# A change to a kernel

A Trainium2 kernel in raw Bass. Each change is traced through the code before it is run; then its result is given, and at the end why.

## The inputs

From the reference program:

~~~python
kernel_name = 'mk_pixart_seq_d4_seqx_r8_2be6e0'
~~~

The reference program's inputs, by name, type and shape:

~~~text
x: float32 [8, 56, 128]
ctx_1024: float32 [8, 1500, 128]
cond_1024: float32 [8, 128]
L0_xcond_Wq: float32 [128, 128]
L0_xcond_bq: float32 [128]
L0_xcond_Wkv: float32 [128, 256]
L0_xcond_bkv: float32 [256]
L0_xcond_Wp: float32 [128, 128]
L0_xcond_bp: float32 [128]
L0_xcond_Wss_q: float32 [128, 256]
L0_xcond_bss_q: float32 [256]
L0_xcond_Wss_kv: float32 [128, 256]
L0_xcond_bss_kv: float32 [256]
L1_xcond_ln_gamma: float32 [128]
L1_xcond_ln_beta: float32 [128]
L1_xcond_Wq: float32 [128, 128]
L1_xcond_Wk: float32 [128, 128]
L1_xcond_Wv: float32 [128, 128]
L1_xcond_router_W: float32 [384, 3]
L1_xcond_router_b: float32 [3]
L1_xcond_e_w1: float32 [3, 384, 256]
L1_xcond_e_b1: float32 [3, 256]
L1_xcond_e_w2: float32 [3, 256, 128]
L1_xcond_e_b2: float32 [3, 128]
L1_xcond_gate_w1: float32 [384, 128]
L1_xcond_gate_b1: float32 [128]
L1_xcond_gate_w2: float32 [128, 128]
L1_xcond_gate_b2: float32 [128]
L1_xcond_out_w: float32 [128, 128]
L1_xcond_out_b: float32 [128]
L2_xcond_W_mod: float32 [128, 768]
L2_xcond_b_mod: float32 [768]
L2_xcond_W_qkv: float32 [128, 384]
L2_xcond_b_qkv: float32 [384]
L2_xcond_W_proj: float32 [128, 128]
L2_xcond_b_proj: float32 [128]
L2_xcond_W_qc: float32 [128, 128]
L2_xcond_b_qc: float32 [128]
L2_xcond_W_kvc: float32 [128, 256]
L2_xcond_b_kvc: float32 [256]
L2_xcond_W_cproj: float32 [128, 128]
L2_xcond_b_cproj: float32 [128]
L2_xcond_W_mlp1: float32 [128, 512]
L2_xcond_b_mlp1: float32 [512]
L2_xcond_W_mlp2: float32 [512, 128]
L2_xcond_b_mlp2: float32 [128]
L3_xcond_adaln_w: float32 [128, 768]
L3_xcond_adaln_b: float32 [768]
L3_xcond_qkv_w: float32 [128, 384]
L3_xcond_qkv_b: float32 [384]
L3_xcond_sa_proj_w: float32 [128, 128]
L3_xcond_sa_proj_b: float32 [128]
L3_xcond_q_w: float32 [128, 128]
L3_xcond_q_b: float32 [128]
L3_xcond_kv_w: float32 [128, 256]
L3_xcond_kv_b: float32 [256]
L3_xcond_ca_proj_w: float32 [128, 128]
L3_xcond_ca_proj_b: float32 [128]
L3_xcond_fc1_w: float32 [128, 512]
L3_xcond_fc1_b: float32 [512]
L3_xcond_fc2_w: float32 [512, 128]
L3_xcond_fc2_b: float32 [128]
~~~

## The kernel

This version passes the check below. Parts that the changes do not touch are left out, as marked.

~~~python
from contextlib import ExitStack
import concourse.bass as bass
import numpy as np
from concourse import mybir
F32 = mybir.dt.float32
F32R = mybir.dt.float32r
BF16 = mybir.dt.bfloat16
ALU = mybir.AluOpType
ACT = mybir.ActivationFunctionType
AX = mybir.AxisListType
B, LQ, D = 8, 56, 128
S = 1500
NH, HD = 16, 8
NT = B * LQ
NC = 12
CK = S // NC
KB = 500
NJ = S // KB
CJ = KB // CK
HQ = NH * LQ
HALF = HQ // 2
# ... lines 22 to 26 left out
OW = HD + 1
# ... lines 28 to 30 left out
E_N = 3
RING = 3
# ... lines 33 to 88 left out
class Ticks:
    def __init__(self, sem, names):
        assert len(set(names)) == len(names), [n for n in names if names.count(n) > 1]
        self.sem, self.names, self.at = sem, names, 0
    def done(self, ins, name):
        assert self.names[self.at] == name, (self.names[self.at], name)
        self.at += 1
        return ins.then_inc(self.sem, 1)
    def after(self, name):
        return self.names.index(name) + 1
class Periods:
    def __init__(self, sem, steps):
        self.sem, self.names, self.leads = sem, [n for n, _ in steps], [d for _, d in steps]
# ... lines 102 to 111 left out
    def done(self, ins, name):
# ... lines 113 to 120 left out
        return ins.then_inc(self.sem, step)
# ... lines 122 to 126 left out
    def after(self, name, n):
        return n * len(self.names) + self.place(name, 0)
def wait_steps(eng, n, *steps):
    last = {}
    for plan, name, d in steps:
        last[plan] = max(last.get(plan, -9999), plan.place(name, d))
# ... lines 133 to 148 left out
def pixart_program(nc, ctx_nat, ctx_T, x_T, cond_T, weights, vectors, consts, out):
    ctx = ExitStack()
    with ctx:
        def sb(name, shape, dt=F32):
            return ctx.enter_context(nc.sbuf_tensor(name, shape, dt))
        def pb(name, shape):
            return ctx.enter_context(nc.psum_tensor(name, shape, F32))
        def sem(name):
            return ctx.enter_context(nc.semaphore(name))
# ... lines 158 to 161 left out
        cond_sb = sb("cond_sb", [D, B])
        cond_t = sb("cond_t", [D, B])
# ... lines 164 to 170 stand in the diff
        norm_all = sb("norm_all", [CK, B, 2, NC])
        norm_now = sb("norm_now", [CK, 2, NC])
        hat_sb = sb("hat_sb", [CK, NC, D])
        ctxT_sb = sb("ctxT_sb", [D, S])
        key_sb = sb("key_sb", [D, S])
        keyr_sb = sb("keyr_sb", [D, S], F32R)
        part_sb = sb("part_sb", [D, 3, S], BF16)
        qpart_sb = sb("qpart_sb", [D, 3, NT], BF16)
        kstack = sb("kstack", [D, 2, PAIRS, S], BF16)
# ... lines 180 to 188 left out
        val_sb = sb("val_sb", [CK, 2, NC, len(GROUPS) * GW])
        qblkr = sb("qblkr", [D, 2, HQ], F32R)
        prob_sb = sb("prob_sb", [D, 2, HQ])
        max_sb = sb("max_sb", [D, NG, NJ])
# ... lines 193 to 205 left out
        ring_ps = pb("ring_ps", [D, RING, 512])
# ... lines 207 to 210 left out
        def vec(name, j=0, half=False):
# ... lines 212 to 232 left out
        rw_sb = ctxT_sb[:, 0:9 * D].rearrange("p (e m) -> p e m", m=D)
# ... lines 234 to 238 left out
        def stack_queries(sp, ready, stacked):
            for part in range(3):
                ready(sp, part)
                for slot, (_, qpart) in enumerate(SLOTS):
# ... lines 243 to 247 left out
        def stack_keys(sp, src, part, u, cols, stacked):
            for slot, (kpart, _) in enumerate(SLOTS):
# ... lines 250 to 252 left out
        class Heads:
            def __init__(self, tag, wkey, wval, bkey, bval, hat, modulated=False):
                self.tag, self.wkey, self.wval, self.bkey, self.bval = tag, wkey, wval, bkey, bval
                self.hat, self.modulated = hat, modulated
                J = range(NJ)
# ... lines 258 to 273 stand in the diff
                LEAD = {"S": 0, "P": 0, "E": 0, "O": -1, "s": -1, "n": -1}
                def lead(n):
                    return 1 if n in ("norm", "shift0", "shift1") else LEAD.get(n[0], 1)
# ... lines 277 to 284 left out
                for eng, order in self.orders.items():
                    for which in (False, True):
# ... lines 287 to 293 stand in the diff
                self.reader = {}
                for j in J:
                    self.reader |= {f"T{j}": ("act", f"T{j}"), f"K{j}": ("act", f"K{j}"), f"V{j}": ("act", f"V{j}")}
                for m in mm:
# ... lines 298 to 306 stand in the diff
                plan = self.at(eng, name)[0]
                return plan.sem, plan.after(name, n)
            def done(self, eng, ins, name):
                self.at(eng, name)[0].done(ins, name)
            def ring_read(self, name):
                bank, lead = self.bank[name], self.lead(name)
                last = self.users.get(bank)
                self.users[bank] = (name, lead)
                if last is None:
                    return []
                return [self.at(*self.reader[last[0]], last[1] - lead)]
            def run(self, which, eng, engine, emit, prev, cur, nxt):
                batches = {-1: prev, 0: cur, 1: nxt}
# ... lines 320 to 328 left out
                for name in self.orders[eng]:
                    if self.at(eng, name)[0] in plans and batches[self.lead(name)]:
                        emit(name, batches[self.lead(name)], prev, cur, nxt)
                for plan in plans:
                    plan.end()
            def pe_step(self, pe):
                def emit(name, batch, prev, cur, nxt):
                    n, u, half = batch
                    free = self.ring_read(name) if name in self.bank else []
                    ps = ring_ps[:, self.bank[name], :] if name in self.bank else None
                    if name[0] == "T":
                        wait_steps(pe, n, *([self.at("dve", "hatB")] if name == "T0" else []), *free)
                        j = int(name[1:])
                        for c in range(CJ):
                            last = pe.transpose(ps[:, c * CK:(c + 1) * CK], hat_sb[:, j * CJ + c, :],
                                                ident[0:CK, 0:CK])
# ... lines 345 to 360 stand in the diff
                        for i in range(4):
                            last = pe.transpose(ps[0:2, i * D:(i + 1) * D], maxparts[:, i + (3 if name == "MTb" else 0), :],
                                                ident)
                    elif name[0] == "M":
                        j, g = (int(t) for t in name[1:].split("."))
                        wait_steps(pe, n, *([self.at("act", f"kr{j}"), self.at("pool", "qr")] if g == 0 else []),
                                   *free)
                        last = pe.matmul(ps[:, 0:KB], qblkr[:, u, g * 128:(g + 1) * 128],
                                         keyr_sb[:, j * KB:(j + 1) * KB], start=True, stop=True)
                    elif name[0] == "S":
                        c = int(name[1:])
                        need = [self.at("dve", "shift0"), self.at("act", "shift1")] if c == 0 else []
                        if c >= 2:
                            need.append(self.at("act", f"E{c - 2}"))
                        elif prev:
                            need.append(self.at("act", f"E{NC - 2 + c}", -1))
                        wait_steps(pe, n, *need)
                        if c == 0:
                            pe.wait_ge(self.stacked[u], K_REPLICA * (half + 1))
                            pe.wait_ge(self.qstacked, Q_REPLICA)
                        for p in range(PAIRS):
                            at = (p % 4) * 2 * LQ
                            last = pe.matmul(score_ps[0:CK, c % 2, p // 4, at:at + 2 * LQ],
                                             kstack[:, u, p, c * CK:(c + 1) * CK],
                                             qstack[:, :, p, bass.ds(n * LQ, LQ)], start=True, stop=True)
                    elif name[0] == "P":
                        c = int(name[2:])
                        wait_steps(pe, n, self.at("act", f"E{c}"), *([self.at("act", "V2")] if c == 0 else []),
                                   *([self.at("dve", "O", -1)] if c == 0 and prev else []))
                        for g, (h0, nh) in enumerate(GROUPS):
                            q = g % 4
                            at = 0 if g < 4 else 3 * LQ
                            last = pe.matmul(oacc_ps[q * GW:(q + 1) * GW, at:at + nh * LQ],
                                             val_sb[0:CK, u, c, g * GW:(g + 1) * GW],
                                             prob_sb[0:CK, c % 2, h0 * LQ:(h0 + nh) * LQ],
                                             start=(c == 0 and g < 4), stop=(c == NC - 1), skip_group_check=True)
                    elif name == "OT":
# ... lines 398 to 410 left out
            def act_step(self, act):
                def emit(name, batch, prev, cur, nxt):
                    n, u, half = batch
                    ps = ring_ps[:, self.bank[name], :] if name in self.bank else None
                    if name[0] == "T":
# ... lines 416 to 419 left out
                        if self.modulated:
                            ins = act.activation(dst, src, ACT.Identity,
                                                 bias=mod_sb[:, MOD["L0.shift_kv"], bass.ds(n, 1)],
                                                 scale=mod_sb[:, MOD["L0.scale_kv"], bass.ds(n, 1)])
                        else:
                            ins = act.copy(dst, src)
                    elif name[0] in "kK":
                        j = int(name[-1])
                        cols, src = slice(j * KB, (j + 1) * KB), ring_ps[:, self.bank[f"K{j}"], 0:KB]
                        if name[0:2] == "kr":
                            act.wait_ge(*self.after("pe", f"K{j}", n))
                            dst = keyr_sb[:, cols]
                        elif name[0:2] == "k0":
                            if j == 0 and cur:
                                act.wait_ge(self.stacked[1 - u], K_REPLICA * (half + 1 if u else half))
                                wait_steps(act, n, self.at("pool", f"k2.{NJ - 1}", -1))
# ... lines 436 to 438 left out
                        ins = act.activation(dst, src, ACT.Identity, bias=self.bkey)
                    elif name[0] == "V":
                        j = int(name[1:])
                        act.wait_ge(*self.after("pe", name, n))
                        src = ps[0:CK, :].rearrange("p (c k) -> p c k", c=CJ)
                        dst = val_sb[0:CK, u, j * CJ:(j + 1) * CJ, :].rearrange("p c (g k) -> p c g k", k=GW)
                        act.copy(dst[:, :, 0:4, 0:24], src[:, :, 0:96].rearrange("p c (g k) -> p c g k", k=24))
                        ins = act.copy(dst[:, :, 4:6, 0:16], src[:, :, 96:128].rearrange("p c (g k) -> p c g k", k=16))
                    elif name[0] == "E":
                        c = int(name[1:])
                        need = [self.at("pe", f"S{c}")]
                        if c < 2 and prev:
                            need.append(self.at("pe", f"PV{NC - 2 + c}", -1))
                        elif c >= 2:
                            need.append(self.at("pe", f"PV{c - 2}"))
                        wait_steps(act, n, *need)
                        dst = prob_sb[0:CK, c % 2, :].rearrange("p (h q) -> p h q", h=2)
                        ins = act.activation(dst, score_ps[0:CK, c % 2, :, 0:HALF], ACT.Exp)
                    else:
                        act.wait_ge(*self.after("pe", "MTb", n))
                        settle(act)
                        ins = act.copy(*self.shift(1, n))
                    self.done("act", ins, name)
                return emit
            def shift(self, half, n):
                rows = ring_ps[0:2, self.bank[("MTa", "MTb")[half]], :][:, (0, 64)[half]:(0, 64)[half] + HALF]
                return (qstack[SHIFT_ROW:SHIFT_ROW + 2, :, 4 * half:4 * half + 4, bass.ds(n * LQ, LQ)]
                        .rearrange("r e p q -> r p e q"), rows.rearrange("r (p e q) -> r p e q", e=2, q=LQ))
            def dve_step(self, dve):
                def view(base, off, dims):
                    return bass.AP(tensor=base.tensor, offset=base.offset + off, ap=[list(base.ap[0])] + dims)
                def emit(name, batch, prev, cur, nxt):
                    n, u, half = batch
                    ps_ot = ring_ps[0:LQ, self.bank["OT"], :]
                    if name == "norm":
                        ins = dve.tensor_copy(norm_now[:, :, :], norm_all[:, n, :, :])
                    elif name[0:3] == "hat":
                        if name == "hatA":
                            dve.wait_ge(*self.after("dve", "norm", n))
                            dve.wait_ge(self.nat_loaded[u], 16 * (half + 1))
# ... lines 479 to 485 stand in the diff
                        dve.wait_ge(*self.after("pe", name, n))
                        ins = dve.tensor_reduce(max_sb[:, g, j:j + 1], ring_ps[:, self.bank[name], 0:KB], AX.X, ALU.max)
                    elif name == "maxall":
                        dve.wait_ge(*self.after("dve", self.mm[-1], n))
                        ins = dve.tensor_reduce(max1[:, :], max_sb[:, :, :], AX.X, ALU.max)
                    elif name == "maxb":
                        dve.wait_ge(*self.after("dve", "maxall", n))
                        ins = dve.tensor_scalar(maxb[:, :], max1[:, :], -1.0, None, ALU.mult)
                    elif name == "part0":
                        dve.wait_ge(*self.after("dve", "maxb", n))
                        ins = dve.tensor_copy(maxparts[:, :, 0], maxb[:, :])
                    elif name == "part1":
                        ins = dve.scalar_tensor_tensor(maxparts[:, :, 1], max1[:, :], -1.0, maxb[:, :],
                                                       ALU.mult, ALU.subtract)
                    elif name == "shift0":
                        dve.wait_ge(*self.after("pe", "MTa", n))
                        ins = dve.tensor_copy(*self.shift(0, n))
                    elif name == "O":
                        dve.wait_ge(*self.after("pe", f"PV{NC - 1}", n))
                        dve.tensor_copy(o_sb[:, 0:3 * LQ], oacc_ps[:, 0:3 * LQ])
                        ins = dve.tensor_copy(o_sb[0:64, 3 * LQ:5 * LQ], oacc_ps[0:64, 3 * LQ:5 * LQ])
                    elif name == "sum0":
                        dve.wait_ge(*self.after("pe", "OT", n))
                        ins = dve.reciprocal(view(osum_r[:, :], 0, [[1, 3], [3, 4]]),
                                             view(ps_ot, ONE, [[128, 3], [GW, 4]]))
                    elif name == "sum1":
                        ins = dve.reciprocal(view(osum_r[:, :], 12, [[1, 2], [2, 2]]),
                                             view(ps_ot, 384 + ONE, [[64, 2], [GW, 2]]))
                    elif name == "norm0":
                        dve.wait_ge(*self.after("dve", "sum1", n))
                        ins = dve.tensor_tensor(view(on_sb[:, :], 0, [[8, 3], [24, 4], [1, 8]]),
                                                view(ps_ot, 0, [[136, 3], [GW, 4], [1, 8]]),
                                                view(osum_r[:, :], 0, [[1, 3], [3, 4], [0, 8]]), ALU.mult)
                    elif name == "norm1":
                        ins = dve.tensor_tensor(view(on_sb[:, :], 96, [[8, 2], [16, 2], [1, 8]]),
                                                view(ps_ot, 384, [[72, 2], [GW, 2], [1, 8]]),
                                                view(osum_r[:, :], 12, [[1, 2], [2, 2], [0, 8]]), ALU.mult)
                    elif name == "OTT":
                        dve.wait_ge(*self.after("pe", "OTT", n))
                        ins = dve.tensor_scalar(by_batch(o_t)[:, n, :], ring_ps[:, self.bank["OTT"], 0:LQ], self.bval,
                                                None, ALU.add)
                    self.done("dve", ins, name)
                return emit
            def pool_step(self, pool):
                def emit(name, batch, prev, cur, nxt):
                    n, u, half = batch
                    if name == "qr":
                        if cur:
                            pool.wait_ge(*self.after("pe", self.mm[-1], cur[0]))
                        q3 = qblkr[:, u, :].rearrange("p (h q) -> p h q", h=NH)
                        ins = pool.tensor_tensor(q3, by_batch(q_t)[:, n, :].unsqueeze(1).broadcast_to([D, NH, LQ]),
                                                 const_sb[:, C_HEAD:C_HEAD + NH].unsqueeze(2)
                                                 .broadcast_to([D, NH, LQ]), ALU.mult)
                    else:
                        j = int(name[-1])
                        cols = slice(j * KB, (j + 1) * KB)
                        rest = key_sb[:, cols]
                        if name[0] == "r":
                            pool.wait_ge(*self.after("act", f"K{j}", n))
                            ins = pool.tensor_tensor(rest, rest, part_sb[:, 0, cols], ALU.subtract)
                        elif name[1] == "1":
                            pool.wait_ge(*self.after("pool", f"rest{j}", n))
                            settle(pool)
                            ins = pool.tensor_copy(part_sb[:, 1, cols], rest)
                        else:
                            pool.wait_ge(*self.after("pool", f"k1.{j}", n))
                            ins = pool.tensor_tensor(part_sb[:, 2, cols], rest, part_sb[:, 1, cols], ALU.subtract)
                    self.done("pool", ins, name)
# ... lines 554 to 556 left out
            def first_context(self, eng, engine):
                self.run("context", eng, engine, self.emitter(eng)(engine), None, None, (0, 0, 0))
            def first_queries(self, eng, engine):
                self.run("queries", eng, engine, self.emitter(eng)(engine), None, None, (0, 0, 0))
            def later(self, eng, engine):
# ... lines 562 to 574 stand in the diff
                stack_keys(sp, part_sb, 0, u, slice(0, S), self.stacked[u])
                sp.wait_ge(*self.after("pool", f"k1.{NJ - 1}", n))
# ... lines 577 to 591 stand in the diff
                    self.sync_batch(sp, (2 * j + 1, 1, j), (2 * j + 2, 0, j + 1))
                    self.sync_batch(sp, (2 * j + 2, 0, j + 1), (2 * j + 3, 1, j + 1))
                self.sync_batch(sp, (B - 3, 1, B // 2 - 2), (B - 2, 0, B // 2 - 1))
                self.sync_batch(sp, (B - 2, 0, B // 2 - 1), (B - 1, 1, B // 2 - 1))
        class Own:
            def __init__(self, tag, wval, bval):
                self.wval, self.bval = wval, bval
                names = ("values_made", "values_in", "max_scores", "maxima", "max_parts", "shifts_turned", "shifts_in",
# ... lines 600 to 606 stand in the diff
                    last = pe.matmul(score_ps[0:LQ, 0, b // 4, (b % 4) * D:(b % 4 + 1) * D], by_batch(xh_t)[:, b, :],
                                     self.wval, start=True, stop=True)
                last.then_inc(s["values_made"], 1)
# ... lines 610 to 633 left out
                def pair(i, more):
# ... lines 635 to 644 left out
                            scores(2 * i + 2 + r, r)
                    pe.wait_ge(s["normed"], i + 2)
                    pe.wait_ge(s["finished"], i + 1)
# ... lines 648 to 659 stand in the diff
                    act.copy(own_val[:, 4 * i:4 * i + 4, :, 0:HD],
                             score_ps[0:LQ, 0, i, :].rearrange("p (b h k) -> p b h k", b=4, k=HD))\
                        .then_inc(s["values_in"], 1)
# ... lines 663 to 668 stand in the diff
                        act.wait_ge(s["attended"], 2 * i + r + 1)
                        act.activation(prob_sb[0:LQ, r, :].rearrange("p (h q) -> p h q", h=2),
                                       score_ps[0:LQ, r, :, 0:HALF], ACT.Exp).then_inc(s["probs"], 1)
            def vector(self, dve):
# ... lines 673 to 684 left out
                with dve.Fori(0, B // 2) as i:
                    dve.wait_ge(s["attended"], 2 * i + 4)
                    ps = oacc_ps[0:LQ, 0:2 * NH * OW].rearrange("q (r h k) -> q r h k", r=2, k=OW)
                    dve.reciprocal(own_rec[:, :, :], ps[:, :, :, HD]).then_inc(s["sums"], 1)
                    dve.wait_ge(s["sums"], i + 1)
                    dve.tensor_tensor(own_out[:, :, :].rearrange("q r (h k) -> q r h k", k=HD), ps[:, :, :, 0:HD],
# ... lines 691 to 710 left out
            def sync_shifts(self, sp):
                s = self.s
                sp.wait_ge(s["shifts_in"], 1)
# ... lines 714 to 716 left out
        class Evidence:
            def __init__(self):
                self.pe = Periods(sem("ev_pe_done"), [("S", 1), ("PT0", 0), ("PT1", 0), ("U", 0), ("UT", 0)])
                self.act = Periods(sem("ev_act_done"), [("E", 1)])
# ... lines 721 to 723 left out
                self.loaded = sem("ev_contextT_loaded")
                self.nat_loaded = [sem(f"ev_context_loaded{u}") for u in range(2)]
                self.bank = {"PT0": 0, "PT1": 1, "U": 2, "UT": 0}
            def probs(self, u):
                return (prob_flat if u else key_sb[:, :])[0:LQ, 0:S]
            def scores(self):
                return score_ps[0:LQ, :, :, :].rearrange("p a b c -> p (a b) c")[:, 0:NJ, 0:KB]
            def tensor(self, pe, before):
                P, A, V, G = self.pe, self.act, self.dve, self.pool
                before(pe)
                def body(cur, nxt):
                    P.start(pe, {0: cur, 1: nxt})
                    if nxt:
                        n, u, half = nxt
                        pe.wait_ge(self.loaded, 16 * (n + 1))
                        pe.wait_ge(G.sem, G.after("q", n))
                        if cur:
                            pe.wait_ge(A.sem, A.after("E", n - 1))
                        for j in range(NJ):
                            last = pe.matmul(self.scores()[:, j, :], xslice[:, u, :],
                                             ctxT_sb[:, j * KB:(j + 1) * KB], start=True, stop=True)
                        P.done(last, "S")
                    if cur:
                        n, u, half = cur
                        pe.wait_ge(A.sem, A.after("E", n))
                        for i in range(2):
                            pe.wait_ge(V.sem, V.after(("UT", "PT1")[i], n - 1))
                            settle(pe)
                            for c in range(6):
                                k0 = (6 * i + c) * CK
                                last = pe.transpose(ring_ps[0:CK, self.bank[f"PT{i}"], c * LQ:(c + 1) * LQ],
                                                    self.probs(u)[:, k0:k0 + CK], ident[0:LQ, 0:LQ])
                            P.done(last, f"PT{i}")
                        pe.wait_ge(V.sem, V.after("PT1", n))
# ... lines 758 to 764 stand in the diff
                        P.done(pe.transpose(ring_ps[:, self.bank["UT"], 0:LQ], on_sb[:, :], ident[0:LQ, 0:LQ]), "UT")
                    P.end()
                periods(pe, body)
            def scalar(self, act):
                P, A, V = self.pe, self.act, self.dve
                def body(cur, nxt):
                    A.start(act, {0: cur, 1: nxt})
                    if nxt:
                        n, u, half = nxt
                        act.wait_ge(V.sem, V.after("max", n))
                        if cur:
                            act.wait_ge(V.sem, V.after("U", cur[0] - 1))
                        A.done(act.activation(self.probs(u).rearrange("p (j k) -> p j k", j=NJ), self.scores(),
                                              ACT.Exp, bias=s_max[:, u, :], accum_out=s_sum[:, u, :]), "E")
                    A.end()
                periods(act, body)
            def vector(self, dve):
                P, A, V = self.pe, self.act, self.dve
                def body(cur, nxt):
                    V.start(dve, {0: cur, 1: nxt})
                    if nxt:
                        n, u, half = nxt
                        dve.wait_ge(P.sem, P.after("S", n))
                        V.done(dve.tensor_reduce(s_max[:, u, :], self.scores(), AX.XY, ALU.max, negate=True), "max")
                    if cur:
                        n, u, half = cur
                        for i in range(2):
                            dve.wait_ge(P.sem, P.after(f"PT{i}", n))
                            src = ring_ps[0:CK, self.bank[f"PT{i}"], 0:6 * LQ].rearrange("p (c q) -> p c q", q=LQ)
                            V.done(dve.tensor_copy(hat_sb[:, 6 * i:6 * i + 6, 0:LQ], src), f"PT{i}")
                        dve.wait_ge(A.sem, A.after("E", n))
                        V.done(dve.reciprocal(s_rec[:, :], s_sum[:, u, :]), "rec")
                        dve.wait_ge(V.sem, V.after("rec", n))
                        dve.wait_ge(P.sem, P.after("U", n))
                        V.done(dve.tensor_scalar(on_sb[:, :], ring_ps[0:LQ, self.bank["U"], 0:D], s_rec[:, 0:1], None,
                                                 ALU.mult), "U")
                        dve.wait_ge(P.sem, P.after("UT", n))
                        V.done(dve.tensor_copy(by_batch(o_t)[:, n, :], ring_ps[:, self.bank["UT"], 0:LQ]), "UT")
                    V.end()
                periods(dve, body)
            def gpsimd(self, pool, before):
                P, G = self.pe, self.pool
                before(pool)
                def body(cur, nxt):
                    G.start(pool, {0: cur, 1: nxt})
                    if nxt:
                        n, u, half = nxt
                        if cur:
                            pool.wait_ge(P.sem, P.after("S", cur[0]))
# ... lines 814 to 816 left out
                periods(pool, body)
            def sync(self, sp):
# ... lines 819 to 825 stand in the diff
                    n, u, half = nxt
                    sp.wait_ge(P.sem, P.after("S", n))
# ... lines 828 to 834 stand in the diff
                self.pe = Ticks(sem(f"{tag}_pe_done"), [p[0] for p in products])
                self.act = Ticks(sem(f"{tag}_act_done"), curves)
                self.dve = Ticks(sem(f"{tag}_dve_done"), values)
                self.products = products
            def ps(self, name):
                return ring_ps[:, self.pe.names.index(name) % RING, 0:NT]
            def product(self, pe, name, pairs, out=None):
                i = self.pe.names.index(name)
                if i >= RING:
                    _, reader, step = self.products[i - RING]
                    plan = self.act if reader == "act" else self.dve
                    pe.wait_ge(plan.sem, plan.after(step))
                for k, (lhsT, rhs) in enumerate(pairs):
                    last = pe.matmul(self.ps(name) if out is None else out, lhsT, rhs, start=(k == 0),
# ... lines 849 to 856 left out
            def ln_pe(self, pe, t, x_ready):
                if x_ready:
                    pe.wait_ge(self.dve.sem, self.dve.after(x_ready))
# ... lines 860 to 862 left out
            def ln_act(self, act, t, eps):
                act.wait_ge(self.pe.sem, self.pe.after(f"{t}.var"))
                self.act.done(act.activation(T(7), self.ps(f"{t}.var"), ACT.Sqrt, bias=eps_sb[:, eps:eps + 1]),
                              f"{t}.sd")
            def step(self, dve, ins, name):
                self.dve.done(ins, name)
                dve.wait_ge(self.dve.sem, self.dve.after(name))
            def ln_dve(self, dve, t, meanwhile=None):
                dve.wait_ge(self.pe.sem, self.pe.after(f"{t}.mean"))
                self.step(dve, dve.tensor_tensor(xc_t, x_t, self.ps(f"{t}.mean"), ALU.subtract), f"{t}.xc")
                self.step(dve, dve.tensor_tensor(T(6), xc_t, xc_t, ALU.mult), f"{t}.sq")
                if meanwhile:
                    meanwhile()
# ... lines 876 to 894 left out
        att0 = Heads("att0", w("L0_Wkv", 0, 0, 128), w("L0_Wkv", 0, 128, 128), vec("L0_bkv", 0), vec("L0_bkv", 1),
                     hat=True, modulated=True)
# ... lines 897 to 904 left out
        d2 = Dense("d2", [("ev", "dve", "ev"), *[(f"l{e}", "dve", f"l{e}") for e in range(E_N)],
# ... lines 906 to 937 left out
        def own_pe(d, pe, l, x_ready):
            d.ln_pe(pe, "own", x_ready)
            pe.wait_ge(d.dve.sem, d.dve.after("own.shifted"))
            d.product(pe, "own.q", [(w(NAMES[l]["qkv"], 0, 0, 128), xh_t)])
            d.product(pe, "own.k", [(w(NAMES[l]["qkv"], 0, 128, 128), xh_t)])
        def own_dve(d, dve, l):
            d.ln_dve(dve, "own")
            d.modulate(dve, f"{l}.scale_a", f"{l}.shift_a", "own")
            dve.wait_ge(d.pe.sem, d.pe.after("own.q"))
            d.step(dve, dve.tensor_scalar(q_t, d.ps("own.q"), vec(NAMES[l]["qkv_b"], 0), HD ** -0.5, ALU.add, ALU.mult),
                   "own.q")
            d.split(dve, q_t, [qpart_sb[:, i, :] for i in range(3)], "q")
            dve.wait_ge(d.pe.sem, d.pe.after("own.k"))
            d.step(dve, dve.tensor_scalar(k_t, d.ps("own.k"), vec(NAMES[l]["qkv_b"], 1), None, ALU.add), "own.k")
            d.split(dve, k_t, [kpart_sb[:, i, :] for i in range(3)], "k")
        def last_output(att):
            if isinstance(att, Own):
                return att.s["finished"], B // 2 + 1
            if isinstance(att, Heads):
                return att.after("dve", "OTT", B - 1)
            return att.dve.sem, att.dve.after("UT", B - 1)
        def ready(d, name):
            return lambda eng, part="": eng.wait_ge(d.dve.sem, d.dve.after(f"{name}{part}"))
        a0, a2, a3 = att0, att_ctx["L2"], att_ctx["L3"]
        own2, own3 = att_own["L2"], att_own["L3"]
        buffers_ready = sem("buffers_ready")
        ones_placed = sem("ones_placed")
        stats_loaded = [sem(f"statistics_context_loaded{u}") for u in range(2)]
# ... lines 966 to 976 left out
        def _(sp):
            w0 = W_AT["L1_Wq"][0]
            sp.dma_start(cond_sb[:, :], cond_T).then_inc(loaded_early, 16)
            sp.dma_start(vec_sb[:, :], vectors).then_inc(loaded_early, 16)
            sp.dma_start(const_sb[:, :], consts).then_inc(loaded_early, 16)
# ... lines 982 to 988 stand in the diff
                sp.wait_ge(stats_done, B - 2 + u + 1)
                a0.load_nat(sp, u, u)
            sp.wait_ge(buffers_ready, BUFFERS)
            for u in range(2):
                sp.dma_start(kstack[SHIFT_ROW:SHIFT_ROW + 2, u, :, :],
                             part_sb[0:2, 0, :].unsqueeze(1).broadcast_to([2, PAIRS, S])).then_inc(ones_placed, 16)
            w1 = w0
            sp.dma_start(w_sb[:, w1:W_L3], weights[:, w1:W_L3]).then_inc(loaded_w1, 16)
            stack_queries(sp, ready(d0, "q."), a0.qstacked)
            a0.sync_batch(sp, None, (0, 0, 0))
            a0.sync_later(sp)
            sp.wait_ge(*a0.after("pe", f"V{NJ - 1}", B - 1))
            evi.sync(sp)
            sp.wait_ge(*last_output(evi))
            a2.sync_load(sp)
            own2.sync(sp, ready(d2, "q."), ready(d2, "k."), ready(d2, "own.xc"))
            sp.dma_start(w_sb[:, w1:w1 + L3_COLS], weights[:, W_L3:W_L3 + L3_COLS]).then_inc(loaded_w3, 16)
            own2.sync_shifts(sp)
            a2.sync_batch(sp, None, (0, 0, 0))
            stack_queries(sp, ready(d_mid["L2"], "q."), a2.qstacked)
            a2.sync_later(sp)
            sp.wait_ge(*a2.after("pe", f"S{NC - 1}", B - 1))
            a3.sync_load(sp)
            own3.sync(sp, ready(d_end["L2"], "q."), ready(d_end["L2"], "k."), lambda eng: None)
            own3.sync_shifts(sp)
            a3.sync_batch(sp, None, (0, 0, 0))
            stack_queries(sp, ready(d_mid["L3"], "q."), a3.qstacked)
            a3.sync_later(sp)
# ... lines 1017 to 1021 left out
        def _(pool):
# ... lines 1023 to 1045 left out
            own2.gpsimd(pool, lambda eng: eng.wait_ge(*last_output(evi)),
# ... lines 1047 to 1051 left out
            own3.gpsimd(pool, lambda eng: eng.wait_ge(*a2.after("pe", f"S{NC - 1}", B - 1)),
                        lambda eng: eng.wait_ge(*a2.after("pool", f"k2.{NJ - 1}", B - 1)))
# ... lines 1054 to 1058 left out
        def _(pe):
# ... lines 1060 to 1064 left out
            for i, (_, name, _, j) in enumerate(MODS):
                last = pe.matmul(d.ps("mods")[:, i * B:(i + 1) * B], w(name, 0, j * D, D), cond_silu[:, :],
# ... lines 1067 to 1072 left out
            a0.first_context("pe", pe)
# ... lines 1074 to 1086 left out
            d = d2
# ... lines 1088 to 1099 left out
                pe.wait_ge(d.dve.sem, d.dve.after(f"h{e}1"))
                d.product(pe, f"o{e}", [(w("L1_e_w2", 2 * e + r), hidden[2 * e + r]) for r in range(2)])
            pe.wait_ge(d.dve.sem, d.dve.after("a2"))
# ... lines 1103 to 1110 stand in the diff
                d.product(pe, "proj", [(w(nm["proj"]), o_t)])
                d.ln_pe(pe, "ln", "y.x")
                pe.wait_ge(d.dve.sem, d.dve.after("ln.xh"))
# ... lines 1114 to 1124 left out
                pe.wait_ge(d.dve.sem, d.dve.after("h3"))
                d.product(pe, "y", [(w(nm["w2"], j), T(8 + j)) for j in J4])
                if l == "L2":
# ... lines 1128 to 1135 stand in the diff
            act.wait_ge(consts_ready, CONSTS)
            act.wait_ge(loaded_early, 48)
            d.act.done(act.activation(cond_t[:, :], cond_sb[:, :], ACT.Tanh, scale=0.5), "tanh")
            d.ln_act(act, "ln", 0)
            act.wait_ge(stats_kept, B + 1)
            d.act.done(act.activation(norm_all[:, :, 1, :], ctx_mv[:, :, :, 1], ACT.Sqrt, bias=eps_sb[0:CK, 0:1]),
# ... lines 1142 to 1145 left out
            a0.first_context("act", act)
# ... lines 1147 to 1150 left out
            d = d2
# ... lines 1152 to 1157 left out
            d.act.done(act.activation(T(12), d.ps("g2"), ACT.Tanh, scale=0.25, bias=vec("L1_gate_b2", 0, half=True)),
                       "gt2")
            for i, (e, r) in enumerate(H):
                act.wait_ge(d.dve.sem, d.dve.after(f"u{e}{r}"))
                d.act.done(act.activation(curve[i], hidden[i], ACT.Tanh, scale=0.5), f"t{e}{r}")
# ... lines 1163 to 1170 stand in the diff
                att_ctx[l].later("act", act)
                d = d_end[l]
                d.ln_act(act, "ln", 1)
                for j in J4:
                    act.wait_ge(d.dve.sem, d.dve.after(f"in{j}"))
# ... lines 1176 to 1183 stand in the diff
            dve.wait_ge(consts_ready, CONSTS)
            dve.wait_ge(loaded_early, 48)
            d.step(dve, dve.tensor_scalar(vec_half[:, :], vec_sb[:, :], 0.5, None, ALU.mult), "half")
            dve.wait_ge(d.act.sem, d.act.after("tanh"))
            d.step(dve, dve.scalar_tensor_tensor(cond_silu[:, :], cond_t[:, :], 1.0, cond_sb[:, :], ALU.add, ALU.mult),
                   "silu")
# ... lines 1190 to 1196 stand in the diff
                for c in range(NC):
                    last = dve.bn_aggr(mv_now[:, c, :], bn_tmp[:, c, :])
# ... lines 1199 to 1203 left out
            with dve.Fori(0, (B - 2) // 2) as j:
                for u in range(2):
                    dve.wait_ge(stats_loaded[u], 16 * (j + 1))
                    settle(dve)
                    statistics(u, 2 * j + 2 + u, 2 * j + u)
            def last_statistics(u):
                dve.wait_ge(a0.nat_loaded[u], 16)
                statistics(u, u, B - 2 + u)
            dve.wait_ge(d.pe.sem, d.pe.after("mods"))
            d.step(dve, dve.scalar_tensor_tensor(
                mod_sb[:, :, :], d.ps("mods")[:, 0:len(MODS) * B].rearrange("p (m b) -> p m b", b=B), 0.5,
# ... lines 1215 to 1221 left out
            d.step(dve, dve.tensor_scalar(q_t, d.ps("q"), vec("L0_bq"), HD ** -0.5, ALU.add, ALU.mult), "q")
# ... lines 1223 to 1227 left out
            a0.first_context("dve", dve)
# ... lines 1229 to 1233 left out
            d.step(dve, dve.scalar_tensor_tensor(x_t, d.ps("proj"), vec("L0_bp"), x_t, ALU.add, ALU.add), "x")
# ... lines 1235 to 1356 left out
~~~

## The check

Each version is built for the chip and then run in the instruction-level simulator with its race detector on. The run must end, and the outputs must be finite and agree with the reference within bounds. A version can fail by a data race, a semaphore race, a deadlock, NaN or inf, wrong values, a read of memory that it has not written, or a refusal by the build. The simulator fills memory that was never written with NaN and refuses most reads of bytes that still belong to an earlier tile.

## Change 1, to the kernel above

~~~diff
--- before.py
+++ after.py
@@ -164,7 +164,7 @@
         cond_silu = sb("cond_silu", [D, B])
         mod_sb = sb("mod_sb", [D, len(MODS), B])
         mean_mat = sb("mean_mat", [D, D])
-        nat_sb = sb("nat_sb", [CK, 2, NC, D])
+        nat_sb = sb("nat_sb", [D, 2, NC, D])
         ctx_mv = sb("ctx_mv", [CK, B, NC, 2])
         mv_now = sb("mv_now", [CK, NC, 2])
         bn_tmp = sb("bn_tmp", [CK, NC, 6])
@@ -258,16 +258,26 @@
                 mm = [f"M{j}.{g}" for j in J for g in range(NG)]
                 self.mm = mm
                 T3 = [f"T{j}" for j in J] if hat else []
-                beside = {1: ["OT"], 3: ["OTT"] + T3, 4: ["K0"], 5: mm[0:3], 6: ["K1"] + mm[3:6], 7: mm[6:9],
-                          8: ["K2"] + mm[9:12], 9: mm[12:15], 10: mm[15:18], 11: mm[18:21]}
+                if hat:
+                    beside = {1: ["OT"], 3: ["OTT"] + T3, 4: ["K0"], 5: mm[0:3], 6: ["K1"] + mm[3:6], 7: mm[6:9],
+                              8: ["K2"] + mm[9:12], 9: mm[12:15], 10: mm[15:18], 11: mm[18:21]}
+                else:
+                    beside = {0: ["K0"], 1: ["OT"] + mm[0:1], 2: mm[1:3], 3: ["OTT", "K1"] + mm[3:5], 4: mm[5:7],
+                              5: mm[7:9], 6: ["K2"] + mm[9:11], 7: mm[11:13], 8: mm[13:15], 9: mm[15:17],
+                              10: mm[17:19], 11: mm[19:21]}
                 pe = []
                 for c in range(NC):
                     pe += [f"S{c}", *beside.get(c, [])]
                     if c:
                         pe.append(f"PV{c - 1}")
-                pe += [f"PV{NC - 1}", "V0", "MTa", "MTb", "V1", "V2"]
-                act = ["E0", "E1", "E2", "E3", *T3, "E4", "kr0", "k0.0", "K0", "E5", "E6", "kr1", "k0.1", "K1", "E7",
-                       "E8", "kr2", "k0.2", "K2", "E9", "E10", "E11", "V0", "shift1", "V1", "V2"]
+                pe += [f"PV{NC - 1}", "V0", "V1", "MTa", "MTb", "V2"]
+                act = []
+                for c in range(NC):
+                    act += [f"E{c}", *(T3 if c == 3 else [])]
+                    for j in J:
+                        if f"K{j}" in beside.get(c, []):
+                            act += [f"kr{j}", f"k0.{j}", f"K{j}"]
+                act += ["V0", "V1", "shift1", "V2"]
                 dve = ["O", *(["norm", "hatA"] if hat else []), "sum0", "sum1", "norm0", "norm1",
                        *(["hatB"] if hat else []), "OTT", *mm, "maxall", "maxb", "part0", "part1", "shift0"]
                 pool = ["qr", *[f"{s}{j}" for j in J for s in ("rest", "k1.", "k2.")]]
@@ -287,7 +297,7 @@
                         steps = [(n, lead(n)) for n in order if context(eng, n) == which]
                         kind = "context" if which else "attention"
                         self.plans[eng, which] = Periods(sem(f"{tag}_{eng}_{kind}_done"), steps) if steps else None
-                self.loaded = sem(f"{tag}_contextT_loaded") if not hat else None
+                self.loaded = [sem(f"{tag}_contextT_loaded{u}") for u in range(2)] if not hat else None
                 self.nat_loaded = [sem(f"{tag}_context_loaded{u}") for u in range(2)] if hat else None
                 self.stacked = [sem(f"{tag}_keys_stacked{u}") for u in range(2)]
                 self.qstacked = sem(f"{tag}_queries_stacked")
@@ -298,9 +308,12 @@
                     self.reader[m] = ("dve", m)
                 self.reader |= {"MTa": ("dve", "shift0"), "MTb": ("act", "shift1"), "OT": ("dve", "norm1"),
                                 "OTT": ("dve", "OTT")}
-                uses = [n for n in pe if n in self.reader]
-                self.bank = {n: i % RING for i, n in enumerate(uses)}
+                self.bank = {m: i % 2 for i, m in enumerate(mm)}
+                self.bank |= {"OT": 2, "OTT": 1, "T0": 2, "T1": 0, "T2": 1, "K0": 2, "K1": 2, "K2": 2, "V0": 2, "V1": 0,
+                              "MTa": 1, "MTb": 2, "V2": 0}
                 self.users = {}
+            def context_T(self, u):
+                return ctxT_sb[:, :] if self.hat else nat_sb[:, u, :, :].rearrange("p c k -> p (c k)")[:, 0:S]
             def at(self, eng, name, d=0):
                 return self.plans[eng, self.context(eng, name)], name, d
             def after(self, eng, name, n):
@@ -345,16 +358,16 @@
                     elif name[0] == "K":
                         j = int(name[1:])
                         if self.loaded and j == 0:
-                            pe.wait_ge(self.loaded, 16 * (n + 1))
+                            pe.wait_ge(self.loaded[u], 16 * (half + 1))
                         wait_steps(pe, n, *([self.at("act", f"T{j}")] if self.hat else []), *free)
-                        last = pe.matmul(ps[:, 0:KB], self.wkey, ctxT_sb[:, j * KB:(j + 1) * KB],
+                        last = pe.matmul(ps[:, 0:KB], self.wkey, self.context_T(u)[:, j * KB:(j + 1) * KB],
                                          start=True, stop=True)
                     elif name[0] == "V":
                         j = int(name[1:])
                         wait_steps(pe, n, *free)
                         for c in range(CJ):
                             k0 = (j * CJ + c) * CK
-                            last = pe.matmul(ps[0:CK, c * D:(c + 1) * D], ctxT_sb[:, k0:k0 + CK], self.wval,
+                            last = pe.matmul(ps[0:CK, c * D:(c + 1) * D], self.context_T(u)[:, k0:k0 + CK], self.wval,
                                              start=True, stop=True)
                     elif name[0:2] == "MT":
                         wait_steps(pe, n, self.at("dve", "part1"), *free)
@@ -479,7 +492,7 @@
                             if cur:
                                 dve.wait_ge(*self.after("pe", f"T{NJ - 1}", n - 1))
                         for c in (range(6) if name == "hatA" else range(6, NC)):
-                            ins = dve.tensor_scalar(hat_sb[:, c, :], nat_sb[:, u, c, :], norm_now[:, 0, c:c + 1],
+                            ins = dve.tensor_scalar(hat_sb[:, c, :], nat_sb[0:CK, u, c, :], norm_now[:, 0, c:c + 1],
                                                     norm_now[:, 1, c:c + 1], ALU.add, ALU.mult)
                     elif name[0] == "M":
                         j, g = (int(t) for t in name[1:].split("."))
@@ -562,13 +575,18 @@
                 emit = self.emitter(eng)(engine)
                 later_periods(engine, lambda prev, cur, nxt: self.run(None, eng, engine, emit, prev, cur, nxt))
             def load_nat(self, sp, n, u):
-                sp.dma_start(nat_sb[:, u, :, :], ctx_nat[n]).then_inc(self.nat_loaded[u], 16)
+                sp.dma_start(nat_sb[0:CK, u, :, :], ctx_nat[n]).then_inc(self.nat_loaded[u], 16)
+            def load_T(self, sp, n, u):
+                sp.dma_start(self.context_T(u), ctx_T[n]).then_inc(self.loaded[u], 16)
             def sync_batch(self, sp, cur, nxt):
                 n, u, half = nxt
                 last = isinstance(n, int) and n == B - 1
                 if self.hat and cur and not last:
                     sp.wait_ge(*self.after("dve", "hatB", cur[0]))
                     self.load_nat(sp, n + 1, 1 - u)
+                if not self.hat and cur and not last:
+                    sp.wait_ge(*self.after("pe", f"V{NJ - 1}", cur[0]))
+                    self.load_T(sp, n + 1, 1 - u)
                 if cur:
                     sp.wait_ge(*self.after("pe", f"S{NC - 1}", cur[0] - 1))
                 sp.wait_ge(*self.after("act", f"k0.{NJ - 1}", n))
@@ -577,15 +595,13 @@
                 stack_keys(sp, part_sb, 1, u, slice(0, S), self.stacked[u])
                 sp.wait_ge(*self.after("pool", f"k2.{NJ - 1}", n))
                 stack_keys(sp, part_sb, 2, u, slice(0, S), self.stacked[u])
-                if not self.hat and not last:
-                    sp.wait_ge(*self.after("pe", f"V{NJ - 1}", n))
-                    sp.dma_start(ctxT_sb[:, :], ctx_T[n + 1]).then_inc(self.loaded, 16)
             def sync_load(self, sp):
                 if self.hat:
                     self.load_nat(sp, 0, 0)
                     self.load_nat(sp, 1, 1)
                 else:
-                    sp.dma_start(ctxT_sb[:, :], ctx_T[0]).then_inc(self.loaded, 16)
+                    self.load_T(sp, 0, 0)
+                    self.load_T(sp, 1, 1)
             def sync_later(self, sp):
                 self.sync_batch(sp, (0, 0, 0), (1, 1, 0))
                 with sp.Fori(0, (B - 4) // 2) as j:
@@ -600,7 +616,7 @@
                          "scores", "probs", "attended", "sums", "normed", "turned", "finished", "rows_clear",
                          "shifts_placed", "queries_stacked", "keys_stacked")
                 self.s = {n: sem(f"{tag}_{n}") for n in names}
-            def tensor(self, pe, x_ready):
+            def tensor(self, pe, x_ready, meanwhile):
                 s = self.s
                 x_ready(pe)
                 for b in range(B):
@@ -648,12 +664,13 @@
                     for r in range(2):
                         last = pe.transpose(ring_ps[:, 1, r * LQ:(r + 1) * LQ], own_out[:, r, :], ident[0:LQ, 0:LQ])
                     last.then_inc(s["turned"], 1)
+                meanwhile()
                 pe.wait_ge(s["shifts_placed"], 32)
                 for r in range(2):
                     scores(r, r)
                 for i in range(B // 2):
                     pair(i, i < B // 2 - 1)
-            def scalar(self, act):
+            def scalar(self, act, meanwhile):
                 s = self.s
                 act.wait_ge(s["values_made"], 1)
                 for i in range(2):
@@ -663,6 +680,7 @@
                 act.wait_ge(s["shifts_turned"], 1)
                 act.copy(own_shift[:, :, :], ring_ps[:, 0, 0:D].rearrange("p (e q) -> p e q", e=2))\
                     .then_inc(s["shifts_in"], 1)
+                meanwhile()
                 with act.Fori(0, B // 2) as i:
                     for r in range(2):
                         act.wait_ge(s["scores"], 2 * i + r + 1)
@@ -758,7 +776,7 @@
                         pe.wait_ge(self.nat_loaded[u], 16 * (half + 1))
                         for c in range(NC):
                             last = pe.matmul(ring_ps[0:LQ, self.bank["U"], 0:D], hat_sb[:, c, 0:LQ],
-                                             nat_sb[:, u, c, :], start=(c == 0), stop=(c == NC - 1))
+                                             nat_sb[0:CK, u, c, :], start=(c == 0), stop=(c == NC - 1))
                         P.done(last, "U")
                         pe.wait_ge(V.sem, V.after("U", n))
                         settle(pe)
@@ -819,7 +837,7 @@
                 P = self.pe
                 sp.dma_start(ctxT_sb[:, :], ctx_T[0]).then_inc(self.loaded, 16)
                 for u in range(2):
-                    sp.dma_start(nat_sb[:, u, :, :], ctx_nat[u]).then_inc(self.nat_loaded[u], 16)
+                    sp.dma_start(nat_sb[0:CK, u, :, :], ctx_nat[u]).then_inc(self.nat_loaded[u], 16)
                 def body(cur, nxt):
                     if not nxt or isinstance(nxt[0], int) and nxt[0] == B - 1:
                         return
@@ -828,7 +846,7 @@
                     sp.dma_start(ctxT_sb[:, :], ctx_T[n + 1]).then_inc(self.loaded, 16)
                     if cur:
                         sp.wait_ge(P.sem, P.after("U", cur[0]))
-                        sp.dma_start(nat_sb[:, 1 - u, :, :], ctx_nat[n + 1]).then_inc(self.nat_loaded[1 - u], 16)
+                        sp.dma_start(nat_sb[0:CK, 1 - u, :, :], ctx_nat[n + 1]).then_inc(self.nat_loaded[1 - u], 16)
                 periods(sp, body)
         class Dense:
             def __init__(self, tag, products, curves, values):
@@ -982,7 +1000,7 @@
             with sp.Fori(0, (B - 2) // 2) as j:
                 for u in range(2):
                     sp.wait_ge(stats_done, 2 * j + u + 1)
-                    sp.dma_start(nat_sb[:, u, :, :], ctx_nat[2 * j + 2 + u]).then_inc(stats_loaded[u], 16)
+                    sp.dma_start(nat_sb[0:CK, u, :, :], ctx_nat[2 * j + 2 + u]).then_inc(stats_loaded[u], 16)
             sp.dma_start(w_sb[:, 0:w0], weights[:, 0:w0]).then_inc(loaded_w0, 16)
             sp.dma_start(x_t, x_T).then_inc(loaded_x, 16)
             for u in range(2):
@@ -1103,8 +1121,7 @@
             d.product(pe, "out", [(w("L1_out_w"), T(14))])
             own_pe(d, pe, "L2", "x")
             pe.wait_ge(d.dve.sem, d.dve.after("own.k"))
-            a2.first_context("pe", pe)
-            own2.tensor(pe, ready(d2, "own.k"))
+            own2.tensor(pe, ready(d2, "own.k"), lambda: a2.first_context("pe", pe))
             for l in ("L2", "L3"):
                 d, nm = d_mid[l], NAMES[l]
                 pe.wait_ge(*last_output(att_own[l]))
@@ -1128,8 +1145,7 @@
                     pe.wait_ge(loaded_w3, 16)
                     own_pe(d, pe, "L3", "y.x")
                     pe.wait_ge(d.dve.sem, d.dve.after("own.k"))
-                    a3.first_context("pe", pe)
-                    own3.tensor(pe, ready(d, "own.k"))
+                    own3.tensor(pe, ready(d, "own.k"), lambda: a3.first_context("pe", pe))
         @block.scalar
         def _(act):
             d = d0
@@ -1163,8 +1179,7 @@
             d.ln_act(act, "own", 1)
             d.act.done(act.activation(norm_all[:, :, 1, :], ctx_mv[:, :, :, 1], ACT.Sqrt, bias=eps_sb[0:CK, 1:2]),
                        "c.sd")
-            a2.first_context("act", act)
-            own2.scalar(act)
+            own2.scalar(act, lambda: a2.first_context("act", act))
             for l in ("L2", "L3"):
                 d_mid[l].ln_act(act, "ln", 1)
                 att_ctx[l].first_queries("act", act)
@@ -1176,8 +1191,7 @@
                     d.act.done(act.activation(scratch(j), scratch(j), ACT.Tanh, scale=GELU_IN), f"t{j}")
                 if l == "L2":
                     d.ln_act(act, "own", 1)
-                    a3.first_context("act", act)
-                    own3.scalar(act)
+                    own3.scalar(act, lambda: a3.first_context("act", act))
         @block.vector
         def _(dve):
             d = d0
@@ -1190,7 +1204,7 @@
             def statistics(u, n, k):
                 dve.wait_ge(stats_kept, k + 1)
                 for c in range(NC):
-                    last = dve.bn_stats(bn_tmp[:, c, :], nat_sb[:, u, c, :])
+                    last = dve.bn_stats(bn_tmp[:, c, :], nat_sb[0:CK, u, c, :])
                 last.then_inc(stats_done, 1)
                 dve.wait_ge(stats_done, k + 3)
                 settle(dve)
~~~

### Trace

1. The diff, in order.
 - `nat_sb` grows from 125 to 128 partitions, [128, 2, 12, 128].
 - For `hat=False`, a new `beside` table gives the PE order. The end of PE becomes `V0, V1, MTa, MTb, V2`, and `act` is rebuilt from `beside`. The `dve` and `pool` lists are context lines, unchanged.
 - `loaded` becomes two semaphores.
 - `bank` becomes a fixed map: M alternates 0/1, K0-K2, OT, V0 and MTb use 2, OTT and MTa use 1, V1 and V2 use 0.
 - `context_T(u)` reads `nat_sb` slot u for `hat=False`. K and V use it.
 - `load_nat`, bn_stats, the hat step and Evidence slice `nat_sb[0:CK]`.
 - `load_T`, `sync_batch` and `sync_load` prefetch ctx_T into two slots.
 - `own.tensor` and `own.scalar` take `meanwhile`, and first_context moves inside them on PE and ScalarE.

2. Space and shape. The bytes per partition of `nat_sb` are unchanged, since SBUF reserves them on all partitions: 2*12*128*4 = 24,576. `rearrange("p c k -> p (c k)")[:, 0:S]` gives 1500 of 1536 columns, and the DMA fills exactly [128, 1500]. Closed: every column K and V read (up to 1499) is written under that name.

3. Do the slot loads count correctly? `sync_load` loads batches 0 and 1, so each semaphore reaches 16. Trip (0→1): cur 0, n=1, u=1, so it waits for V2 of batch 0 and loads batch 2 into slot 0, bringing `loaded[0]` to 32. K0 of batch 2 (u=0, half=1) waits for `16 * (half + 1)` = 32. Middle trip (3→4): V2 of 3, then load 5 into slot 1, third load, 48; batch 5 has half 2, which wants 48. Last, (6→7): `last` is true, no load. Eight loads, four per slot. Each overwrite waits on V2 of the slot's former owner, so it is ordered.

4. Is `nat_sb` still in use when a2 loads? `sp.wait_ge(*last_output(evi))` waits for Evidence's UT of batch 7, which follows its last U, the last reader of `nat_sb`. For a3, `a2.after("pe", "S11", B - 1)` is waited on; V2 of batch 7 was issued in the preceding period. Matmuls complete in program order by the Trainium skill's TensorE page, so this closes.

5. Does the moved first_context clash with Own in the ring? Own's shifts go to bank 0, read by `act.copy(own_shift...)`. First-context V1 writes bank 0 with `users` empty there, so no direct wait. But K1 in bank 2 waits for act K0, K2 for act K1, V0 for act K2, and act's context run begins only after the shift copy on the same ScalarE queue, which the skill calls strict FIFO. V1 follows V0 on PE. No unordered access appears on the printed lines; the early part of `own.tensor` is left out.

6. Is the new PE order compatible with the DVE order? For `hat=False`, NG = 7 (21 M steps over 3 j). From the table, one period with prev, cur and nxt runs on PE:
 `S0, K0, S1, OT, M0.0, PV0, S2, M0.1, M0.2, PV1, S3, OTT, K1, M0.3, M0.4, ...`
 The DVE list is `["O", "sum0", "sum1", "norm0", "norm1", "OTT", *mm, ...]` (without hat steps). `run` emits `for name in self.orders[eng]`, so these are the queue orders.

7. Banks for the first M steps: M0.0 is 0, M0.1 is 1, M0.2 is 0. `ring_read("M0.2")` finds `users[0] = ("M0.0", 1)`, so it returns the reader `("dve", "M0.0")` with d = 1 - 1 = 0. The M branch passes `*free` to `wait_steps`. PE therefore stops before M0.2 until DVE has finished reducing M0.0 of the same batch.

8. When can DVE reduce M0.0? In its own order it comes after OTT. The OTT branch has `dve.wait_ge(*self.after("pe", "OTT", n))`, n being prev. PE issues OTT only after S3, behind M0.2. So PE M0.2 waits for DVE M0.0, which is queued behind DVE OTT, which waits for PE OTT, which is queued behind PE M0.2. Is there an escape?

9. Tests of that cycle. `lead`: OTT starts with "O", lead -1; M has lead 1. In a period where both prev and nxt exist, both are emitted. In the first later period prev is None, so OTT is skipped on both engines and the M steps pass. The second later period has prev = 0, cur = 1, nxt = 2, so the cycle closes. In the former table OTT stood at c=3 and M0.0 at c=5, so OTT always preceded every M, matching the DVE list. The hat branch keeps that. Only the `hat=False` branch puts three M steps before OTT, with two banks for them. The lines that build `orders` are left out; they are untouched by the diff, and the printed `dve` list is the one they have to take.

10. Other places. The new table holds 1 + 10*2 = 21 M steps, so none is lost. OT in bank 2 waits for act K0, which sits right after E0; K1 waits for DVE norm1, before OTT on DVE. MTa in bank 1 waits for DVE M2.5, before part1. V2 waits for act V1, ahead of shift1 on ScalarE. These orders agree with each other.

11. Weighing. The slot prefetch and the moved first_context close. The M0.2/OTT cycle needs no timing: it is fixed by the two queue orders and is met in a2's second later period. The forecast is that PE and DVE stop there for ever, with ScalarE, GpSimd and the sync queue stalling behind them.

Verdict before the run: it deadlocks (chance of passing: 4 in 100).

### Result

The version failed with a data race.

~~~text
PsumBankConflict: PSUM bank conflict (core 0): Activation READ(ring_ps) and the earlier PE WRITE(ring_ps) both use PSUM bank 5, partitions 0-31, and nothing orders them: the earlier instruction is PE instruction #2276 and engine Activation is only synchronized with PE instructions through #2268.
Prior Instruction I-3286 :  PE Matmult out=[dt.float32@ring_ps_set+375:[[1536, 128], [1, 125]]] in=[dt.float32@const_sb_set:[[144, 125], [1, 125]], dt.float32@hat_sb_set+896:[[1536, 125], [1, 128]]] start_tensor_calc=True stop_tensor_calc=True is_transpose=True tile_size=(128, 128) tile_position=(0, 0)  update:S[att2_pe_context_done]++1
Current Instruction I-7477 : ACT TensorCopy wait:S[own2_shifts_turned]>=1 out=[dt.bfloat16@own_shift_set:[[128, 128], [1, 128]]] in=[dt.float32@ring_ps_set:[[1536, 128], [1, 128]]]  update:S[own2_shifts_in]++1
~~~

## Trying a fix

The ScalarE instruction is `act.copy(own_shift...)` in `own2.scalar`: it waits for `own2_shifts_turned` and reads bank 0 of `ring_ps`. PE #2276 reads `hat_sb+896`, chunk 7, and writes column 375: it is the fourth transpose of `T1`, so att2 takes the hat path. The new map gives `T1` bank 0. The moved `meanwhile()` issues it after the shift transposes, and `users` is still empty, so nothing holds it for the copy. The sync reaches #2268; `T0` and `T1` are the eight transposes behind it. Step 5 looked only at `V1`. PE needs `shifts_in` before `meanwhile()`, which covers both layers. The cycle of steps 6 to 9 lies behind this race: `M0.2` and bank 1's `M0.1` precede `OTT` on PE but follow it on DVE, so `OTT` moves ahead of `M0.1`.

~~~diff
--- before.py
+++ after.py
@@ -263,5 +263,5 @@
                               8: ["K2"] + mm[9:12], 9: mm[12:15], 10: mm[15:18], 11: mm[18:21]}
                 else:
-                    beside = {0: ["K0"], 1: ["OT"] + mm[0:1], 2: mm[1:3], 3: ["OTT", "K1"] + mm[3:5], 4: mm[5:7],
+                    beside = {0: ["K0"], 1: ["OT"] + mm[0:1], 2: ["OTT"] + mm[1:3], 3: ["K1"] + mm[3:5], 4: mm[5:7],
                               5: mm[7:9], 6: ["K2"] + mm[9:11], 7: mm[11:13], 8: mm[13:15], 9: mm[15:17],
                               10: mm[17:19], 11: mm[19:21]}
@@ -665,4 +665,5 @@
                         last = pe.transpose(ring_ps[:, 1, r * LQ:(r + 1) * LQ], own_out[:, r, :], ident[0:LQ, 0:LQ])
                     last.then_inc(s["turned"], 1)
+                pe.wait_ge(s["shifts_in"], 1)
                 meanwhile()
                 pe.wait_ge(s["shifts_placed"], 32)
~~~

The shift copy now finishes before PE writes any context bank, and its own wait is on transposes already issued, so no cycle arises. With `OTT` ahead of `M0.1`, its bank was last used by `MTa`, whose reader is in the earlier period, and DVE can reach `mm`. The count of M steps stays 21. The remaining risk is the path without hat, which had not run, and the left-out aliases of `nat_sb`. Chance of passing: 75 in 100.

The patched version passed the check.

The pass confirms both hunks together: no race and no deadlock remained in the run; no chip ran it. The `shifts_in` wait cures the bank 0 race. The `OTT` hunk was not tested alone. Held too is `T0`, which writes bank 2 and could overlap the copy; a wait before `T1` would do. "`users` is still empty" is false at `T1`: `T0` has entered bank 2. "Looked only at `V1`" is false: step 5 also follows K1, K2 and V0.

## Why change 1 failed

A bank tracker orders only the uses that it has seen, and `users` has no entry for Own's use of bank 0. Formerly first_context preceded Own on both engines, so T1 came before the transpose that `shifts_turned` signals, and queue order protected it.

The second rule is for in-order queues: a step that waits for another engine's reader must not stand ahead of the step which that engine's queue needs first. The old table kept OTT ahead of every M.

A chip would be harmed by the race: the Trainium skill's PSUM page says a TensorE write and a ScalarE read overlapping on one bank and quadrant are not arbitrated, raise an error and mostly give wrong data, and a T1 finished early would replace the shifts.

The trace in hindsight. Step 5 went wrong. It concluded "No unordered access appears on the printed lines" after taking V1 for first context's first write to bank 0. The T branch waits only for `hatB` (T0 alone) and `*free`, which is empty for a bank's first user. Checking the hat branch as well would have shown the race that a hat instance has. Step 1's list of banks left out T0, T1 and T2. The lines that set a2's flag are left out, and only the report's T1 under `att2` shows that a2 is hat. Step 11 repeated the error in saying that the moved first_context closes.

Step 4 named V2 as the last `nat_sb` reader; for a2, a hat instance, DVE's hat steps read it. They precede T0, so the order still holds.

Step 2 misstated a product: 2*12*128*4 is 12,288 bytes, not 24,576; that the bytes per partition are unchanged still holds.

Steps 6 to 9 describe a cycle that the printed `hat=False` orders do contain. They missed that OTT, in bank 1, also waits for DVE's M0.1, so moving it ahead of M0.2 alone would not do. Placing the cycle "in a2's second later period" was wrong, since a2 is hat. The race came first, so the run never reached the cycle. The patched version puts OTT ahead of M0.1 and lacks it. Which instance has `hat=False` stands in left-out lines, so the printed text does not show where the cycle would have been met.

To carry over. When a block of one engine's work moves behind another user of shared PSUM banks, list the first write to each bank in every variant of the block, and look for an order after the earlier user's reader, by a direct wait or through a chain of waits and queue order, because a bank tracker that starts empty adds none.
